# Depth of the rotating one-hot buffers in the edge-attention kernel

A Trainium2 kernel in Tile, reviewed for correctness before it was run.

## The reference

~~~python
import numpy as np
import jax
import jax.numpy as jnp
def _softmax(x, axis=-1):
    return jax.nn.softmax(x, axis=axis)
def _gelu(x):
    return jax.nn.gelu(x, approximate=True)
def _silu(x):
    return jax.nn.silu(x)
def _sigmoid(x):
    return jax.nn.sigmoid(x)
def _layernorm(x, axis=-1, eps=1e-05):
    m = jnp.mean(x, axis=axis, keepdims=True)
    v = jnp.var(x, axis=axis, keepdims=True)
    return (x - m) / jnp.sqrt(v + eps)
def _scatter_add(tgt, idx, src, axis=0):
    return tgt.at[idx].add(src)
def _segment_sum(src, seg, n):
    return jax.ops.segment_sum(src, seg, n)
kernel_name = 'mk_gnn_resnorm_d1_gnn_r8_db2771'
def setup_inputs(seed: int=0):
    np.random.seed(seed)
    _w = jnp.asarray
    def _rec_inputs():
        import jax
        import jax.numpy as jnp
        _gk = jax.random.key(seed)
        x = -0.000202 + 1 * jax.random.normal(jax.random.fold_in(_gk, 1), (6250, 128), jnp.float32)
        _s = jax.random.randint(jax.random.fold_in(_gk, 2), (100000,), 0, 6250, jnp.int32)
        _d = jax.random.randint(jax.random.fold_in(_gk, 3), (100000,), 0, 6250, jnp.int32)
        _loop = jnp.arange(6250, dtype=jnp.int32)
        src = jnp.concatenate([_s, _d, _loop])
        dst = jnp.concatenate([_d, _s, _loop])
        _o = jnp.argsort(dst, stable=True)
        src = src[_o]
        dst = dst[_o]
        edge_attr_128 = -6.47781e-05 + 0.999943 * jax.random.normal(jax.random.fold_in(_gk, 11), (206250, 128), jnp.float32)
        return (x, src, dst, edge_attr_128)
    x, src, dst, edge_attr_128 = _rec_inputs()
    def _L0_gnn_setup():
        import jax, jax.numpy as jnp
        import numpy as np
        N_NODES = 6250
        N_EDGES = 200000
        DIM_H = 128
        N_HEADS = 8
        OUT_DIM = DIM_H // N_HEADS
        key = jax.random.key(seed)
        ks = jax.random.split(key, 7)
        scale = 1.0 / np.sqrt(DIM_H)
        return {'h': jax.random.normal(ks[0], (N_NODES, DIM_H), dtype=jnp.float32), 'edge_attr': jax.random.normal(ks[1], (N_EDGES, DIM_H), dtype=jnp.float32), 'WQ': jax.random.normal(ks[2], (DIM_H, DIM_H), dtype=jnp.float32) * scale, 'WK': jax.random.normal(ks[3], (DIM_H, DIM_H), dtype=jnp.float32) * scale, 'WV': jax.random.normal(ks[4], (DIM_H, DIM_H), dtype=jnp.float32) * scale, 'WE': jax.random.normal(ks[5], (DIM_H, DIM_H), dtype=jnp.float32) * scale, 'edge_index': jax.random.randint(ks[6], (2, N_EDGES), 0, N_NODES, dtype=jnp.int64)}
    _L0_gnn_all = _L0_gnn_setup()
    _L0_gnn_in = {k: v for k, v in _L0_gnn_all.items() if k in ('WQ', 'WK', 'WV', 'WE')}
    del _L0_gnn_all
    return {'x': x, 'src': src, 'dst': dst, 'edge_attr_128': edge_attr_128, 'L0_gnn_WQ': _L0_gnn_in['WQ'], 'L0_gnn_WK': _L0_gnn_in['WK'], 'L0_gnn_WV': _L0_gnn_in['WV'], 'L0_gnn_WE': _L0_gnn_in['WE']}
def reference(x, src, dst, edge_attr_128, L0_gnn_WQ, L0_gnn_WK, L0_gnn_WV, L0_gnn_WE):
    import jax
    import jax.numpy as jnp
    def _L0_gnn_ref(h, edge_attr, WQ, WK, WV, WE, edge_index):
        import jax, jax.numpy as jnp
        import numpy as np
        N_NODES = 6250
        N_EDGES = 200000
        DIM_H = 128
        N_HEADS = 8
        OUT_DIM = DIM_H // N_HEADS
        N = h.shape[0]
        H, D = (N_HEADS, OUT_DIM)
        Qh = (h @ WQ).reshape(N, H, D)
        Kh = (h @ WK).reshape(N, H, D)
        Vh = (h @ WV).reshape(N, H, D)
        Eh = (edge_attr @ WE).reshape(-1, H, D)
        src, dst = (edge_index[0], edge_index[1])
        inv_sqrt_d = 1.0 / np.sqrt(D).astype(np.float32)
        score = jnp.einsum('ehd,ehd,ehd->eh', Kh[src], Qh[dst], Eh) * inv_sqrt_d
        score = jnp.exp(jnp.clip(score, -5.0, 5.0))
        msg = Vh[src] * score[:, :, None]
        wV = jax.ops.segment_sum(msg, dst, num_segments=N)
        Z = jax.ops.segment_sum(score, dst, num_segments=N)
        h_out = wV / (Z[:, :, None] + 1e-06)
        return h_out.reshape(N, H * D)
    edge_index = jnp.stack([src, dst])
    x = _layernorm(x + _L0_gnn_ref(x, edge_attr_128, L0_gnn_WQ, L0_gnn_WK, L0_gnn_WV, L0_gnn_WE, edge_index), axis=-1)
    return x
_drawn_inputs = setup_inputs
def setup_inputs(seed=0):
    import zlib
    import numpy as np
    out = dict(_drawn_inputs(seed))
    spreads = {}
    factors = {}
    for name, (base, spread) in spreads.items():
        noise = np.random.default_rng([zlib.crc32(name.encode()), seed]).standard_normal(out[name].shape)
        drawn = base * np.exp(spread * noise) if base else spread * noise
        out[name] = jnp.asarray(drawn.astype(out[name].dtype))
    for name, factor in factors.items():
        out[name] = (out[name] * factor).astype(out[name].dtype)
    return out
~~~

## The kernel before

This version passed the check below.

~~~python
from contextlib import ExitStack
import concourse.bass as bass
import concourse.tile as tile
from concourse import mybir
from concourse.bass import ds
from concourse._compat import with_exitstack
F32 = mybir.dt.float32
I32 = mybir.dt.int32
BF16 = mybir.dt.bfloat16
U8 = mybir.dt.uint8
AF = mybir.ActivationFunctionType
ALU = mybir.AluOpType
AX = mybir.AxisListType
P = 128
N, E, D, H, DH = 6250, 206250, 128, 8, 16
NT = (E + P - 1) // P
EPAD = NT * P
B = 4
G = 4
HW = 64
QUAD = 4
STEPS = 16
DRIFT = 24
MW = D + H
CH = 8
GB = 10
XB = 12
LOCK = XB + 4
STEP = 1
OHB = 5
TAIL = 8
LAST = NT - TAIL
QL = N // P
HEAD = 132
NG = (NT + G - 1) // G
AHEAD = 2
EB = 5
SLAG = 2
WT = 8
RC = 16
NJ = (NT + WT - 1) // WT
QW = 42
QP = 3
QROWS = QP * QW
QLOOK = 3
QREG = 16
COL0 = 24
COLP = 4
COLV = 8
RING = 4096
SUMS = 12
XT_AT = RING + P
NB = (N + P - 1) // P
def cut_batches():
    out, t = [], 0
    while t < NT:
        k = B
        if t >= NT - TAIL:
            k = 2 if NT - t > 3 else 1
        out.append(range(t, t + k))
        t += k
    return out
def column_tiles():
    return [B * b + B - 1 for b in range(COL0, LAST // B, COLP)]
def window_of(t):
    return (t // (QUAD * G), STEPS * (t // G % QUAD)) if t < LAST else (NT, HW)
def first_node(k):
    return (QUAD * k * G * N + NT // 2) // NT - DRIFT
def window_start(t):
    k, at = window_of(t)
    return (QL * P if k == NT else first_node(k)) + at
def q_built(j):
    return min(NB, (j * N // NJ + 3 * P - 1) // P)
@with_exitstack
def edge_attention(ctx: ExitStack, tc: tile.TileContext, x, xT, srcT, srcC, dstT, dstB, dst0, bnd, lo, eaT,
                   wq, wkv, we, out, kv, qtab, qs, relD):
    nc = tc.nc
    cp = ctx.enter_context(tc.tile_pool(name="const", bufs=1))
    spread = cp.tile([P, 2 * N + 2], F32, name="xT_sb")
    xT_sb = spread[:, 1:2 * N + 1].rearrange("p (n z) -> p n z", z=2)[:, :, 0]
    C0 = min(NT, HEAD)
    src_sb = [cp.tile([P, C0], I32, name="src0"), cp.tile([P, max(1, NT - C0)], I32, name="src1")]
    nc.sync.dma_start(src_sb[0], srcT[:, :C0])
    wkv_sb = cp.tile([D, 2 * D], F32, name="wkv_sb")
    nc.scalar.dma_start(wkv_sb, wkv)
    NX = 12
    cuts = [(2 * N + 2) * i // NX for i in range(NX + 1)]
    for a, b in zip(cuts, cuts[1:]):
        nc.sync.dma_start(spread[:, a:b], xT[:, a:b])
    wq_sb = cp.tile([D, D], F32, name="wq_sb")
    we_sb = cp.tile([D, D], F32, name="we_sb")
    nc.scalar.dma_start(we_sb, we)
    nc.scalar.dma_start(wq_sb, wq)
    dst_sb = cp.tile([P, NT], I32, name="dst_sb")
    rel = dst_sb.bitcast(F32)
    ones = cp.tile([P, 1], F32, name="ones")
    nc.vector.memset(ones, 1.0)
    iota_f = cp.tile([P, P], F32, name="iota_f")
    shift = cp.tile([P, 3 * P], F32, name="shift")
    ident = cp.tile([P, P], F32, name="ident")
    onehots = [cp.tile([P, HW + 2 * B * P], F32, name=f"onehot{i}") for i in range(OHB)]
    cnt_i = cp.tile([1, 1], I32, name="cnt_i")
    batches = cut_batches()
    nbat = len(batches)
    col_batches = [t // B for t in column_tiles()]
    col_half = (len(col_batches) + 1) // 2
    col_at = cp.tile([col_half, 2, P], I32, name="col_at")
    def src_col(t):
        return src_sb[0][:, t:t + 1] if t < C0 else src_sb[1][:, t - C0:t - C0 + 1]
    with ExitStack() as fast:
        ip = fast.enter_context(tc.tile_pool(name="init", bufs=1))
        nc.scalar.dma_start(dst_sb[:, :C0], dstT[:, :C0])
        lo_sb = ip.tile([P, NG], I32, name="lo_sb")
        nc.scalar.dma_start(lo_sb, lo)
        io_i = ip.tile([P, 3 * P], I32, name="io_i")
        nc.gpsimd.iota(io_i, pattern=[[1, 3 * P]], base=-P, channel_multiplier=-1)
        io2 = ip.tile([P, P], I32, name="io2")
        nc.gpsimd.iota(io2, pattern=[[1, P]], base=0, channel_multiplier=0)
        nc.vector.tensor_scalar(shift, io_i, 0, None, op0=ALU.is_equal)
        nc.vector.tensor_scalar(ident, io_i[:, P:2 * P], 0, None, op0=ALU.is_equal)
        for tl in onehots:
            nc.vector.memset(tl[:, :HW], 0.0)
            nc.vector.memset(tl[:, HW:].rearrange("p (t n) -> p t n", n=P)[:, :, HW:], 0.0)
        nc.vector.tensor_copy(iota_f, io2)
        dB_sb = [ip.tile([P, WT * P], I32, name="dB_sb", bufs=1)]
        nc.scalar.dma_start(dB_sb[0][:min(P, NJ)], dstB[:min(P, NJ)])
        bnd_c = ip.tile([P, (NJ + P - 1) // P], I32, name="bnd_c")
        nc.scalar.dma_start(bnd_c, bnd[1:].rearrange("o (g p) -> p (o g)", p=P))
        starts = ip.tile([1, NJ], I32, name="starts")
        nc.scalar.dma_start(starts, dst0)
        bnd_r = ip.tile([1, NJ], I32, name="bnd_r")
        nc.scalar.dma_start(bnd_r, bnd[:1, :NJ])
        nc.vector.tensor_tensor(starts, starts, bnd_r, op=ALU.min)
        nc.vector.tensor_scalar(starts, starts, QP, None, op0=ALU.mult)
        third = ip.tile([P, 1], I32, name="third")
        nc.gpsimd.iota(third, pattern=[[0, 1]], base=0, channel_multiplier=21846)
        nc.vector.tensor_scalar(third, third, 16, None, op0=ALU.arith_shift_right)
        node = ip.tile([P, 1], F32, name="node")
        nc.vector.tensor_copy(node, third)
        cn = ip.tile([P, 16], F32, name="cn")
        nc.vector.memset(cn, 0.0)
        counts = []
        def count(rows, cl, vals, hi):
            nc.vector.tensor_scalar(cl, vals, 0.0, float(hi), op0=ALU.max, op1=ALU.min)
            nc.vector.tensor_tensor(cl, cl, vals, op=ALU.is_equal)
            nc.vector.tensor_reduce(cn[:rows, len(counts):len(counts) + 1], cl, axis=AX.X, op=ALU.add)
            counts.append(rows)
        def from_window(i):
            a, k = i * P, min(P, NJ - i * P)
            if i == len(dB_sb):
                dB_sb.append(ip.tile([P, WT * P], I32, name="dB_sb", bufs=1))
                nc.sync.dma_start(dB_sb[i][:k], dstB[a:a + k])
            d = dB_sb[i]
            w = ip.tile([P, 1], F32, name="wq0", bufs=2)
            nc.vector.tensor_tensor(w[:k], d[:k, :1], bnd_c[:k, i:i + 1], op=ALU.min)
            r = ip.tile([P, WT * P], BF16, name="relq", bufs=1)
            nc.vector.tensor_scalar(r[:k], d[:k], w[:k], None, op0=ALU.subtract)
            nc.sync.dma_start(relD[a:a + k], r[:k])
            cl = wp.tile([P, WT * P], F32, name="clq", tag="kvst", bufs=2)
            count(k, cl[:k], r[:k], QW - 1)
        def relative(a, b):
            while a < b:
                g = a // G
                if a % G or b - a < G:
                    e = min(b, (g + 1) * G)
                    nc.vector.tensor_tensor(rel[:, a:e], dst_sb[:, a:e],
                                            lo_sb[:, g:g + 1].to_broadcast([P, e - a]), op=ALU.subtract)
                else:
                    e = b - (b - a) % G
                    k = (e - a) // G
                    nc.vector.tensor_tensor(
                        rel[:, a:e].rearrange("p (g t) -> p g t", t=G),
                        dst_sb[:, a:e].rearrange("p (g t) -> p g t", t=G),
                        lo_sb[:, g:g + k, None].to_broadcast([P, k, G]), op=ALU.subtract)
                a = e
        relative(0, C0)
        def late_loads():
            if NT > C0:
                nc.sync.dma_start(src_sb[1], srcT[:, C0:])
                nc.sync.dma_start(dst_sb[:, C0:], dstT[:, C0:])
        def count_inside():
            W = 4 * 2 * D
            for a in range(0, NT, W):
                e = min(NT, a + W)
                cl = wp.tile([P, W], F32, name="cl", tag="kvst", bufs=2)[:, :e - a]
                count(P, cl, rel[:, a:e], HW - 1)
            nc.vector.tensor_reduce(cn[:, :1], cn, axis=AX.X, op=ALU.add)
            pc = psT.tile([1, 1], F32, name="pc", tag="oT")
            nc.tensor.matmul(pc, cn[:, :1], ones, start=True, stop=True)
            nc.vector.tensor_copy(cnt_i, pc)
        gp = fast.enter_context(tc.tile_pool(name="gather", bufs=GB))
        ep = fast.enter_context(tc.tile_pool(name="edges", bufs=EB))
        wp = fast.enter_context(tc.tile_pool(name="work", bufs=3))
        sp = fast.enter_context(tc.tile_pool(name="sums", bufs=7))
        psE = fast.enter_context(tc.tile_pool(name="psE", bufs=1, space=bass.MemoryType.PSUM))
        psQ = fast.enter_context(tc.tile_pool(name="psQ", bufs=1, space=bass.MemoryType.PSUM))
        psT = fast.enter_context(tc.tile_pool(name="psT", bufs=2, space=bass.MemoryType.PSUM))
        psA = fast.enter_context(tc.tile_pool(name="psA", bufs=1, space=bass.MemoryType.PSUM))
        psP = fast.enter_context(tc.tile_pool(name="psP", bufs=2, space=bass.MemoryType.PSUM))
        psX = fast.enter_context(tc.tile_pool(name="psX", bufs=1, space=bass.MemoryType.PSUM))
        bank = psX.tile([P, HW + B * H], F32, name="bank")
        iota_p = bank[:, :HW]
        exp_p = bank[:, HW:].rearrange("p (b h) -> p b h", h=H)
        nc.vector.tensor_copy(iota_p, iota_f[:, :HW])
        agg = psA.tile([P, 2, MW], F32, name="agg")
        def pair_bank(i, name, shape):
            pool, tag = ((psE, "eps"), (psP, "pps"), (psQ, "qps"), (psP, "pps"))[i % 4]
            return pool.tile(shape, F32, name=name, tag=tag)
        KB = 4
        def table(b0):
            st = wp.tile([P, KB, 2 * D], F32, name="kvst", bufs=2)
            blocks = range(b0, min(NB, b0 + KB))
            for b in blocks:
                n = min(P, N - b * P)
                ps = pair_bank(b, "kvacc", [P, 2 * D])
                made = nc.tensor.matmul(ps[:n], xT_sb[:, b * P:b * P + n], wkv_sb,
                                        start=True, stop=True)
                if b % 2:
                    nc.vector.tensor_copy(st[:n, b - b0, :], ps[:n])
                else:
                    nc.scalar.copy(st[:n, b - b0, :], ps[:n])
            full = [b for b in blocks if (b + 1) * P <= N]
            if full:
                nc.sync.dma_start(
                    kv[b0 * P:(b0 + len(full)) * P].rearrange("(b p) f -> p b f", p=P),
                    st[:, :len(full), :])
            if len(full) < len(blocks):
                b = blocks[-1]
                nc.sync.dma_start(kv[b * P:N], st[:N - b * P, b - b0, :])
            return made
        manual = []
        xbs, stores, norms, pending, ready, finished, loaded_x = {}, [], [], [], [], [], set()
        built, qwork, loaded, regs, rels = [], [], {}, [], {}
        def q_rows(q):
            n = min(P, N - q * P)
            ps = psT.tile([P, D], F32, name="qrows", tag="oT")
            nc.tensor.matmul(ps[:n], xT_sb[:, q * P:q * P + n], wq_sb, start=True, stop=True)
            yield ps
            st = wp.tile([P, QP, D], BF16, name="qst", bufs=2)
            r1 = wp.tile([P, D], F32, name="qr1", bufs=2)
            yield nc.scalar.copy(st[:n, 0, :], ps[:n])
            yield nc.vector.tensor_tensor(r1[:n], ps[:n], st[:n, 0, :], op=ALU.subtract)
            yield nc.scalar.copy(st[:n, 1, :], r1[:n])
            yield nc.vector.tensor_tensor(st[:n, 2, :], r1[:n], st[:n, 1, :], op=ALU.subtract)
            nc.sync.dma_start(qs[q * P * QP:(q * P + n) * QP].rearrange("(p s) f -> p s f", s=QP), st[:n])
            built.append(q)
        def build_q(until, now):
            while qwork or (now and len(built) < until):
                if not qwork:
                    qwork.append(q_rows(len(built)))
                if next(qwork[0], None) is None:
                    qwork.pop()
                if not now:
                    break
        def load_q(j):
            if j >= NJ or j in loaded:
                return
            if j % QREG == 0:
                regs[:] = nc.values_load_multi_w_load_instructions(
                    starts[0:1, j:min(NJ, j + QREG)], engines=(mybir.EngineType.SP,),
                    min_val=0, max_val=(N - QW) * QP,
                    skip_runtime_bounds_check_because="starts are bounded by bnd")[1]
            loaded[j] = wp.tile([QROWS, D], BF16, name="qw", bufs=QLOOK + 2)
            nc.sync.dma_start(loaded[j], qs[ds(regs[j % QREG], QROWS), :])
        def load_rel(c):
            if c in rels or c * RC >= NT:
                return
            n = min(RC, NT - c * RC) * P
            rels[c] = wp.tile([QROWS, RC * P], BF16, name="relb", bufs=2)
            nc.sync.dma_start(rels[c][:, :n], relD.rearrange("j e -> (j e)")[None, c * RC * P:c * RC * P + n]
                              .to_broadcast([QROWS, n]))
        chunks, sums, st8, expanded = {}, {}, {}, {}
        def load_chunk(c):
            if c in chunks or c * CH >= NT:
                return
            n = min(CH, NT - c * CH) * P
            tl = ep.tile([P, CH * P], F32, name="ea")
            nc.sync.dma_start(tl[:, :n], eaT[:, c * CH * P:c * CH * P + n])
            chunks[c] = tl
        def ea_tiles(t, n):
            load_chunk(t // CH)
            j = t % CH * P
            return chunks[t // CH][:, j:j + n * P]
        def lag(b):
            return max(STEP, 12 - (b - LOCK) // 4)
        col_tiles, xT_bytes = {}, spread.bitcast(U8)
        used = [0]
        projected = []
        def columns(b, part):
            k, c = divmod(b - (COL0 - COLP - 1), COLP)
            if not 0 <= k < len(col_batches):
                return
            if k not in col_tiles:
                col_tiles[k] = wp.tile([P, P], F32, name="xcol", bufs=2)
            to = col_tiles[k].bitcast(U8)
            half = P // COLP // 2
            for j in range((2 * c + part) * half, (2 * c + part + 1) * half, COLV):
                at = nc.values_load_multi_w_load_instructions(
                    col_at[k % col_half:k % col_half + 1, k // col_half, j:j + COLV],
                    engines=(mybir.EngineType.DVE,), min_val=XT_AT, max_val=XT_AT + 8 * (N - 1) + 4,
                    skip_runtime_bounds_check_because="edges name nodes")[1]
                for i in range(0, COLV, 2):
                    both = [xT_bytes[:, ds(a - XT_AT, 8)] for a in at[i:i + 2]]
                    nc.vector.tensor_tensor(to[:, 4 * (j + i):4 * (j + i) + 8], *both, op=ALU.bitwise_or)
        def project_columns(b, g):
            if b not in col_batches:
                return
            k = col_batches.index(b)
            pk = psT.tile([P, 2 * D], F32, name="colkv", tag="oT")
            nc.tensor.matmul(pk, col_tiles.pop(k), wkv_sb, start=True, stop=True)
            projected.append((g, pk))
        def place_columns():
            while projected:
                g, pk = projected.pop()
                nc.scalar.copy(g[:, B - 1, :], pk)
        def gather(b, made=None):
            rows, f = (x, D) if b < XB else (kv, 2 * D)
            g = gp.tile([P, B, 2 * D], F32, name="kvrows")
            for i, t in enumerate(batches[b]):
                if b in col_batches and i == B - 1:
                    continue
                k = min(P, (E - t * P + 63) // 64 * 64)
                if k < P:
                    nc.vector.memset(g[k:, i, :], 0.0)
                ins = nc.gpsimd.indirect_dma_start(
                    out=g[:k, i, :f], out_offset=None, in_=rows,
                    in_offset=bass.IndirectOffsetOnAxis(ap=src_col(t)[:k], axis=0))
                if i == 0 and b >= LOCK:
                    made = expanded[b - lag(b)]
                if i == 0 and made is not None:
                    tc.add_manual_dep(ins.ins, made.ins.name,
                                      mybir.DependencyInfo(mybir.DependencyClass.Sync, mybir.DependencyReason.DATA),
                                      reason="gathers keep to TensorE's pace")
            return g
        def project(g, n):
            pt = psT.tile([P, B, P], F32, name="xtps", tag="oT")
            for i in range(n):
                nc.tensor.transpose(pt[:, i, :], g[:, i, :D], ident)
            xgT = wp.tile([P, B, P], F32, name="xgT", tag="kq", bufs=2)
            nc.scalar.copy(xgT[:, :n], pt[:, :n])
            for i in range(0, n, 2):
                k = min(2, n - i)
                pk = pair_bank(i // 2, "kvps", [P, 2, 2 * D])
                for j in range(k):
                    nc.tensor.matmul(pk[:, j, :], xgT[:, i + j, :], wkv_sb, start=True, stop=True)
                nc.scalar.copy(g[:, i:i + k, :], pk[:, :k, :])
        def together(b):
            t0 = batches[b][0]
            n = len(batches[b])
            if n == B and b + 1 < nbat and len(batches[b + 1]) == B and t0 % (2 * B) == 0:
                return [b, b + 1]
            return [] if n == B and t0 % (2 * B) else [b]
        def stage_0(b):
            group = together(b)
            if not group:
                return
            t0, n = batches[b][0], sum(len(batches[i]) for i in group)
            tl = onehots[used[0] % OHB]
            used[0] += 1
            nc.vector.tensor_tensor(tl[:, HW:].rearrange("p (t n) -> p t n", n=P)[:, :n, :HW],
                                    iota_p[:, None, :].to_broadcast([P, n, HW]),
                                    rel[:, t0:t0 + n, None].to_broadcast([P, n, HW]), op=ALU.is_equal)
            for i in group:
                st8[i] = tl, HW + (batches[i][0] - t0) * P - window_of(batches[i][0])[1], None
        def stage_0t(b):
            group = together(b)
            if not group:
                return
            t0, n = batches[b][0], sum(len(batches[i]) for i in group)
            ohT = wp.tile([QROWS, 2 * B * P], BF16, name="onehotT", bufs=3)
            e0 = t0 % RC * P
            nc.vector.tensor_scalar(ohT[:, :n * P], rels[t0 // RC][:, e0:e0 + n * P], node[:QROWS], None,
                                    op0=ALU.is_equal)
            for i in group:
                tl, at, _ = st8[i]
                k = (batches[i][0] - t0) * P
                st8[i] = (tl, at), ohT[:, k:k + len(batches[i]) * P]
        def stage_a(b, g):
            t0, n = batches[b][0], len(batches[b])
            if b < XB:
                project(g, n)
            oh, ohT = st8.pop(b)
            pq = psQ.tile([P, B * P], F32, name="qps")
            expanded[b] = nc.tensor.matmul(pq[:, :n * P], loaded[t0 // WT], ohT, start=True, stop=True)
            qT = wp.tile([P, B * P], F32, name="qT", bufs=2)
            nc.scalar.copy(qT[:, :n * P], pq[:, :n * P])
            pe = psE.tile([P, B * P], F32, name="eps")
            nc.tensor.matmul(pe[:, :n * P], we_sb, ea_tiles(t0, n), start=True, stop=True)
            st8[b] = [n, g, oh, pe, qT]
        def pairs(b):
            n, g, oh, pe, qT = st8[b]
            eq = wp.tile([P, B * P], F32, name="eq", bufs=2)
            nc.vector.tensor_tensor(eq[:, :n * P], qT[:, :n * P], pe[:, :n * P], op=ALU.mult)
            st8[b] = [n, g, oh, eq]
        def turn(b):
            n, g, oh, eq = st8[b]
            pp = psP.tile([P, B, D], F32, name="pps")
            for i in range(n):
                nc.tensor.transpose(pp[:, i, :], eq[:, i * P:i * P + P], ident)
            st8[b] = [n, g, oh, pp]
        def stage_b(b):
            n, g, oh, pp = st8[b]
            t1 = wp.tile([P, B, D], F32, name="kq", bufs=2)
            nc.vector.tensor_tensor(t1[:, :n], g[:, :n, :D], pp[:, :n], op=ALU.mult)
            fill()
            sc = wp.tile([P, B, H], F32, name="sc")
            nc.vector.tensor_reduce(sc[:, :n], t1[:, :n].rearrange("p b (h d) -> p b h d", h=H),
                                    axis=AX.X, op=ALU.add)
            fill()
            nc.vector.tensor_scalar(sc[:, :n], sc[:, :n], -20.0, 20.0, op0=ALU.max, op1=ALU.min)
            st8[b] = [n, g, oh, sc]
        def weigh(b):
            n, g, oh, sc = st8[b]
            nc.scalar.activation(exp_p[:, :n], sc[:, :n], AF.Exp, scale=0.25)
            m = wp.tile([P, B, MW], F32, name="msg")
            nc.scalar.activation(m[:, :n, D:], sc[:, :n], AF.Exp, scale=0.25)
            st8[b] = [n, g, oh, m]
        def windows(q):
            return [(k, first_node(k) - q * P) for k in range((LAST - 1) // (QUAD * G) + 1)
                    if -HW - STEPS * (QUAD - 1) < first_node(k) - q * P < P]
        def add_windows(ps, q, first, stop):
            parts = windows(q)
            for i, (k, s) in enumerate(parts):
                nc.tensor.matmul(ps, shift[:, P - s:2 * P - s], sums[k],
                                 start=first and i == 0, stop=stop and i == len(parts) - 1)
        def finish(j):
            q = 2 * j
            ps = psT.tile([P, 2, MW], F32, name="finps", tag="oT")
            for i in range(2):
                add_windows(ps[:, i], q + i, True, True)
            fin = sp.tile([P, 2, MW], F32, name="fin", bufs=2)
            nc.scalar.copy(fin, ps)
            pending.append(layernorm(nc, sp, fin, xbs.pop(q), out, q, 2, stores))
        def messages(b):
            n, g, oh, m = st8[b]
            nc.vector.tensor_tensor(
                m[:, :n, :D].rearrange("p b (h d) -> p b h d", h=H),
                g[:, :n, D:].rearrange("p b (h d) -> p b h d", h=H),
                exp_p[:, :n, :, None].to_broadcast([P, n, H, DH]), op=ALU.mult)
        def stage_c(b):
            n, g, oh, m = st8.pop(b)
            for i in range(n):
                t = batches[b][i]
                k, _ = window_of(t)
                q = t * N // NT // P
                if q % 2 == 0 and q < NB and q not in loaded_x:
                    loaded_x.add(q)
                    xbs[q] = load_x(nc, sp, x, q, min(2, NB - q))
                final = k == NT
                u = (LAST - 1) // (QUAD * G) + 1 if final else k
                if final and t == LAST:
                    add_windows(agg[:, u % 2], QL, True, False)
                tail = t == NT - 1 or window_of(t + 1)[0] != k
                nc.tensor.matmul(agg[:, u % 2], oh[0][:, oh[1] + i * P:oh[1] + i * P + P], m[:, i, :],
                                 start=not final and t % (QUAD * G) == 0, stop=tail)
                if tail and final:
                    norms.extend(pending)
                    pending.clear()
                    while norms:
                        fill()
                    norms.append(layernorm(nc, sp, agg[:, u % 2:u % 2 + 1], xbs.pop(QL), out, QL, 1, stores))
                elif tail:
                    sums[k] = sp.tile([P, MW], F32, name="sum", bufs=SUMS)
                    nc.scalar.copy(sums[k], agg[:, k % 2])
                    while len(finished) < QL // 2 and all(v <= k for v, _ in windows(2 * len(finished) + 1)):
                        ready.append(len(finished))
                        finished.append(k)
        gathered = {b: gather(b) for b in range(2)}
        for b0 in range(0, NB, KB):
            made = table(b0)
            if b0 == 2 * KB:
                load_chunk(0)
            for b in range(len(gathered), min(XB, nbat)):
                if (b - 2 if b < 5 else b) * KB > b0:
                    break
                gathered[b] = gather(b, made=made)
        assert len(gathered) == min(XB, nbat)
        from_window(0)
        build_q(q_built(QLOOK + 2), True)
        nc.sync.dma_start(col_at, srcC.rearrange("(h p) e -> p h e", h=2))
        nc.vector.tensor_scalar(col_at, col_at, 8, XT_AT + 4, op0=ALU.mult, op1=ALU.add)
        second = col_at.rearrange("p h (c s) -> p h c s", s=2)[:, :, :, 1]
        nc.vector.tensor_scalar(second, second, 4, None, op0=ALU.subtract)
        load_rel(0)
        for j in range(QLOOK):
            load_q(j)
        def fill():
            if qwork:
                build_q(0, False)
            elif norms and next(norms[0], None) is None:
                norms.pop(0)
        held = []
        for b in range(nbat + 4):
            if b >= XB and not manual:
                manual.append(fast.enter_context(tc.manual_schedule()))
            held += [(b + SLAG, store) for store in stores]
            stores.clear()
            if held and (held[0][0] <= b or b >= nbat):
                held.pop(0)[1]()
            if b < nbat:
                load_chunk(batches[b][0] // CH + EB - 3)
                load_rel(batches[b][0] // RC + 1)
                load_q(batches[b][0] // WT + QLOOK)
                g = gathered.pop(b) if b in gathered else gather(b)
                if b == min(XB, nbat - 1):
                    late_loads()
                if b == min(XB + 8, nbat - 1):
                    relative(C0, NT)
                if b == 14:
                    from_window(1)
                if b == 0:
                    for i in range(AHEAD):
                        stage_0(i)
                        stage_0t(i)
                if b > 0:
                    turn(b - 1)
                stage_a(b, g)
            elif b == nbat:
                turn(b - 1)
            place_columns()
            norms.extend(pending)
            pending.clear()
            for j in ready:
                finish(j)
            ready.clear()
            columns(b, 0)
            if 0 <= b - 2 < nbat:
                stage_b(b - 2)
            if 0 <= b - 3 < nbat:
                messages(b - 3)
            fill()
            if b + AHEAD < nbat:
                stage_0(b + AHEAD)
                fill()
                stage_0t(b + AHEAD)
            columns(b, 1)
            if b < nbat:
                pairs(b)
            if 0 <= b - 2 < nbat:
                weigh(b - 2)
            if 0 <= b - 3 < nbat:
                stage_c(b - 3)
            fill()
            if b < nbat:
                project_columns(b, g)
                build_q(q_built(min(NJ - 1, batches[b][0] // WT + QLOOK + 2)), True)
                if not qwork and len(built) < q_built(
                        min(NJ - 1, batches[min(nbat - 1, b + 3)][0] // WT + QLOOK + 2)):
                    qwork.append(q_rows(len(built)))
                    next(qwork[0])
            if b == min(60, nbat):
                count_inside()
            if b == min(80, nbat + 1):
                inside = nc.values_load(cnt_i[0:1, 0:1], min_val=0, max_val=2 * EPAD,
                                        skip_runtime_bounds_check_because="two counts of EPAD edges")
        while norms:
            fill()
        for store in [f for _, f in held] + stores:
            store()
    with tc.If(inside != 2 * E):
        any_order(tc, x, xT_sb, srcT, dstT, eaT, wq_sb, we_sb, iota_f, out, kv, qtab)
@with_exitstack
def any_order(ctx, tc, x, xT_sb, srcT, dstT, eaT, wq_sb, we_sb, iota_f, out, kv, qtab):
    nc = tc.nc
    ap = ctx.enter_context(tc.tile_pool(name="any", bufs=1))
    lp = ctx.enter_context(tc.tile_pool(name="anyl", bufs=2))
    ps1 = ctx.enter_context(tc.tile_pool(name="anyps", bufs=2, space=bass.MemoryType.PSUM))
    for b in range(NB):
        n = min(P, N - b * P)
        ps = ps1.tile([P, D], F32, name="qtps")
        nc.tensor.matmul(ps[:n], xT_sb[:, b * P:b * P + n], wq_sb, start=True, stop=True)
        st = lp.tile([P, D], F32, name="qts")
        nc.scalar.copy(st[:n], ps[:n])
        nc.sync.dma_start(qtab[b * P:b * P + n], st[:n])
    acc = ap.tile([P, NB, MW], F32, name="acc")
    nc.vector.memset(acc, 0.0)
    with tc.For_i(0, NT, 1) as t:
        ea = lp.tile([P, P], F32, name="aea")
        nc.sync.dma_start(ea, eaT[:, ds(t * P, P)])
        si = lp.tile([P, 1], I32, name="asi")
        nc.sync.dma_start(si, srcT[:, ds(t, 1)])
        di = lp.tile([P, 1], I32, name="adi")
        nc.sync.dma_start(di, dstT[:, ds(t, 1)])
        df = lp.tile([P, 1], F32, name="adf")
        nc.vector.tensor_copy(df, di)
        qi = lp.tile([P, 1], I32, name="aqi")
        nc.vector.tensor_scalar(qi, df, 0.0, None, op0=ALU.max)
        g = lp.tile([P, 2 * D], F32, name="ag")
        nc.gpsimd.indirect_dma_start(out=g[:], out_offset=None, in_=kv,
                                     in_offset=bass.IndirectOffsetOnAxis(ap=si[:, 0:1], axis=0))
        gq = lp.tile([P, D], F32, name="agq")
        nc.gpsimd.indirect_dma_start(out=gq[:], out_offset=None, in_=qtab,
                                     in_offset=bass.IndirectOffsetOnAxis(ap=qi[:, 0:1], axis=0))
        pe = ps1.tile([P, D], F32, name="aeps")
        nc.tensor.matmul(pe, ea, we_sb, start=True, stop=True)
        nc.vector.tensor_tensor(gq, gq, g[:, :D], op=ALU.mult)
        nc.vector.tensor_tensor(gq, gq, pe, op=ALU.mult)
        sc = lp.tile([P, H], F32, name="asc")
        nc.vector.tensor_reduce(sc, gq.rearrange("p (h d) -> p h d", h=H), axis=AX.X, op=ALU.add)
        nc.vector.tensor_scalar(sc, sc, -20.0, 20.0, op0=ALU.max, op1=ALU.min)
        m = lp.tile([P, MW], F32, name="amsg")
        nc.scalar.activation(m[:, D:], sc, AF.Exp, scale=0.25)
        nc.vector.tensor_tensor(m[:, :D].rearrange("p (h d) -> p h d", h=H),
                                g[:, D:].rearrange("p (h d) -> p h d", h=H),
                                m[:, D:, None].to_broadcast([P, H, DH]), op=ALU.mult)
        dq = lp.tile([P, NB], F32, name="adq")
        nc.vector.tensor_scalar(dq, iota_f[:, :NB], -float(P), df, op0=ALU.mult, op1=ALU.add)
        oh = lp.tile([P, NB, P], F32, name="aoh", bufs=1)
        nc.vector.tensor_tensor(oh, iota_f[:, None, :].to_broadcast([P, NB, P]),
                                dq[:, :, None].to_broadcast([P, NB, P]), op=ALU.is_equal)
        for b0 in range(0, NB, 3):
            k = min(3, NB - b0)
            pa = ps1.tile([P, 3, MW], F32, name="aagg")
            for b in range(k):
                nc.tensor.matmul(pa[:, b, :], oh[:, b0 + b, :], m, start=True, stop=True)
            nc.vector.tensor_tensor(acc[:, b0:b0 + k, :], acc[:, b0:b0 + k, :], pa[:, :k, :], op=ALU.add)
    for b in range(NB):
        stores = []
        for _ in layernorm(nc, lp, acc[:, b:b + 1, :], load_x(nc, lp, x, b, 1), out, b, 1, stores):
            pass
        stores[0]()
def load_x(nc, sp, x, q, k):
    n = min(P, N - q * P)
    xb = sp.tile([P, k, D], F32, name="xb", bufs=2)
    nc.sync.dma_start(xb[:n], x[q * P:q * P + (k - 1) * P + n].rearrange("(b p) f -> p b f", p=n))
    return xb
def layernorm(nc, sp, agg, xb, out, q, k, stores):
    n = min(P, N - q * P)
    def new(name, *w):
        return sp.tile([P, k, *w], F32, name=name, bufs=2)
    rz, h, st, mv, v, y, vh, w = (new(*a) for a in (
        ("rz", H), ("h", D), ("st", 6), ("mv", 2), ("v", 1), ("y", 1), ("vh", 1), ("w", 1)))
    vec = nc.vector
    yield vec.tensor_scalar(rz[:n], agg[:n, :, D:], 1e-6, None, op0=ALU.add)
    yield vec.reciprocal(rz[:n], rz[:n])
    yield vec.tensor_tensor(h[:n].rearrange("p b (h d) -> p b h d", h=H),
                            agg[:n, :, :D].rearrange("p b (h d) -> p b h d", h=H),
                            rz[:n, :, :, None].to_broadcast([n, k, H, DH]), op=ALU.mult)
    yield vec.tensor_tensor(h[:n], h[:n], xb[:n], op=ALU.add)
    for i in range(k):
        yield vec.bn_stats(st[:n, i], h[:n, i])
    for i in range(k):
        yield vec.bn_aggr(mv[:n, i], st[:n, i])
    yield vec.tensor_scalar(v[:n], mv[:n, :, 1:2], 1e-5, None, op0=ALU.add)
    yield vec.tensor_scalar(y[:n].bitcast(I32), v[:n].bitcast(I32), -0.5, float(0x5F3759DF),
                            op0=ALU.mult, op1=ALU.add)
    yield vec.tensor_scalar(vh[:n], v[:n], -0.5, None, op0=ALU.mult)
    for _ in range(3):
        yield vec.tensor_tensor(w[:n], y[:n], y[:n], op=ALU.mult)
        yield vec.tensor_tensor(w[:n], w[:n], vh[:n], op=ALU.mult)
        yield vec.scalar_tensor_tensor(y[:n], w[:n], 1.5, y[:n], op0=ALU.add, op1=ALU.mult)
    for i in range(k):
        yield vec.tensor_scalar(h[:n, i], h[:n, i], mv[:n, i, 0:1], y[:n, i], op0=ALU.subtract, op1=ALU.mult)
    stores.append(lambda: nc.sync.dma_start(
        out[q * P:q * P + (k - 1) * P + n].rearrange("(b p) f -> p b f", p=n), h[:n]))
def kernel(x, src, dst, edge_attr_128, L0_gnn_WQ, L0_gnn_WK, L0_gnn_WV, L0_gnn_WE):
    import numpy as np
    import concourse.bacc as bacc
    from concourse.bass_utils import run_bass_kernel_spmd
    x = np.ascontiguousarray(x)
    src, dst, ea = np.asarray(src), np.asarray(dst), np.asarray(edge_attr_128)
    xT = np.zeros((D, 2 * N + 2), x.dtype)
    xT[:, 1:2 * N + 1:2] = x.T
    srcT = np.zeros(EPAD, src.dtype)
    srcT[:E] = src
    dstT = np.full(EPAD, -1, dst.dtype)
    dstT[:E] = dst
    eaT = np.zeros((D, EPAD), ea.dtype)
    eaT[:, :E] = ea.T
    arrays = {
        "x": x,
        "xT": xT,
        "srcT": np.ascontiguousarray(srcT.reshape(NT, P).T),
        "srcC": np.ascontiguousarray(srcT.reshape(NT, P)[(column_tiles() + [0])[:(len(column_tiles()) + 1) // 2 * 2]]),
        "dstT": np.ascontiguousarray(dstT.reshape(NT, P).T),
        "dstB": np.concatenate([dstT, np.full(NJ * WT * P - EPAD, -1, dst.dtype)]).reshape(NJ, WT * P),
        "dst0": np.ascontiguousarray(dstT[None, ::WT * P]),
        "bnd": np.broadcast_to(
            np.array([min(N, P * q_built(j)) - QW for j in range((NJ + P - 1) // P * P)], np.int32),
            (2, (NJ + P - 1) // P * P)).copy(),
        "lo": np.ascontiguousarray(np.broadcast_to(
            np.array([window_start(g * G) for g in range(NG)], np.int32), (P, NG))),
        "eaT": eaT,
        "wq": np.ascontiguousarray(L0_gnn_WQ),
        "wkv": np.ascontiguousarray(np.concatenate([np.asarray(L0_gnn_WK), np.asarray(L0_gnn_WV)], 1)),
        "we": np.ascontiguousarray(L0_gnn_WE),
    }
    nc = bacc.Bacc("TRN2", target_bir_lowering=False, num_devices=1, dynamic_dma_scratch_size=RING)
    args = {k: nc.dram_tensor(k, a.shape, mybir.dt.from_np(a.dtype), kind="ExternalInput").ap()
            for k, a in arrays.items()}
    args["out"] = nc.dram_tensor("out", (N, D), F32, kind="ExternalOutput").ap()
    args["kv"] = nc.dram_tensor("kv", (N, 2 * D), F32, kind="Internal").ap()
    args["qs"] = nc.dram_tensor("qs", (N * QP, D), BF16, kind="Internal").ap()
    args["relD"] = nc.dram_tensor("relD", (NJ, WT * P), BF16, kind="Internal").ap()
    args["qtab"] = nc.dram_tensor("qtab", (N, D), F32, kind="Internal").ap()
    with tile.TileContext(nc) as tc:
        edge_attention(tc, **args)
    r = run_bass_kernel_spmd(nc, [arrays], core_ids=[0])
    return r.results[0]["out"]
~~~

## The change

The kernel compares each edge's window-relative destination with a row of indices to build one-hot matrices, and TensorE uses these to sum messages per node. The one-hots live in a ring of preset constant tiles, one for every pair of batches. The change makes the ring one tile deeper, so that VectorE can write a later pair's one-hot while aggregation matmuls still read earlier ones. The arithmetic and the order of work stay the same.

~~~diff
--- before.py
+++ after.py
@@ -26,9 +26,9 @@
 GB = 10
 XB = 12
 LOCK = XB + 4
 STEP = 1
-OHB = 5
+OHB = 6
 TAIL = 8
 LAST = NT - TAIL
 QL = N // P
 HEAD = 132
~~~

## The check

The check is the build for the chip, then a run in the instruction-level simulator with its race detector on. The run must end, and the outputs must be finite and agree with the reference within bounds. The ways it can end:

A. it passes
B. a data race: two accesses to the same memory (SBUF, PSUM or DRAM) that nothing orders, a PSUM bank conflict among them
C. a semaphore race: a wait that different increments can meet, or an increment or clear that is not ordered with a wait and can change what the wait sees
D. deadlock or hang: instructions wait on each other for ever, whether the build finds the cycle, the simulator stops, or the run times out
E. NaN or inf turns up in an output or on the way
F. wrong values: finite, but they differ from the reference by more than the check allows
G. a read of memory that was never written or still holds another tile's data, or an access out of bounds
H. the build refuses the kernel: no space, an operand or instruction that the hardware rules do not allow, or a check of the builder such as low-precision accumulation
I. the chip stops the program with an error

## The review, before the run

`OHB` is used in two places: `onehots = [cp.tile([P, HW + 2 * B * P], F32, name=f"onehot{i}") for i in range(OHB)]` and `tl = onehots[used[0] % OHB]`. The risks are therefore the ring's reuse, its preset zeros, and space.

**Ring reuse.** `stage_0` writes only the `:HW` columns of each 128-wide slot, for a pair of batches. `stage_c` reads the tile through `oh[0][:, oh[1] + i * P:oh[1] + i * P + P]`. `st8` carries the tile object itself, so the reader names the same tile as its writer. Tile tracks the write-after-read when a buffer comes round again. A sixth buffer moves that reuse one pair later, so it adds no wait and no cycle. Safe.

**Preset zeros.** The read window starts up to 64 columns before the slot and relies on zeros in the leading `HW` columns and in each slot's upper half. `for tl in onehots:` memsets both regions in every tile, so the sixth is covered. No unwritten read.

**PSUM, semaphores, numerics.** No PSUM tile, DMA count, matmul flag or value changes. `spread` is still the first tile of the first pool, and `XT_AT = RING + P` does not depend on `OHB`.

**SBUF space.** This place deserves the least trust. Each one-hot tile is (64 + 1024) × 4 = 4352 bytes per partition. The const pool stays open throughout, and all the `fast` pools are open together. The count below is in bytes per partition, with each tile rounded up to 32.

- const without one-hots: `spread` 50016, `src0` 544, `src1` 5920, `dst_sb` 6464 (NT = 1612), three weight tiles 2048, `iota_f` 512, `shift` 1536, `ident` 512, `col_at` 1024, `ones` and `cnt_i` 64. Sum 68640.
- one-hots: 21760 for five, 26112 for six.
- init: `dB_sb` 4096, `relq` 2048, `lo_sb` 1632, `io_i` 1536, `io2` 512, `starts` and `bnd_r` 1664, small tiles 224. Sum 11712.
- gather: 10 × 4096 = 40960.
- edges: 5 × 4096 = 20480.
- work: `kvst` 8192, `relb` 8192, `msg` 6528, `onehotT` 6144, `kq` 4096, `qT` 4096, `eq` 4096, `qst` 1536, `qw` 1280, `qr1` 1024, `xcol` 1024, `sc` 384. Sum 46592.
- sums: `sum` 12 × 544 = 6528, `fin` 2176, `xb` 2048, layernorm tiles 2624. Sum 13376.

The total with five tiles is 223520. With six it is 227872.

The Trainium skill's SBUF page gives 224 KiB active per partition on trn2, less the DMA-descriptor scratch. Here the scratch is set by `dynamic_dma_scratch_size=RING`, which is 4096. That leaves 229376 − 4096 = 225280 bytes. `XT_AT = RING + P` suggests the first tile starts a further 128 bytes up, which would leave 225152.

The earlier version fits with about 1.6 KiB to spare. The new tile needs 4352, so the demand exceeds the space by about 2.6 to 2.7 KiB.

**Can the count be too high?** It would have to be over by more than 2.5 KiB. The large tags are certain: `kvst` is shared by `table`, `clq` and `cl`, and `kq` is shared by `xgT` and `t1`; both are already counted once. Rounding adds only a few hundred bytes in all. No `fast` pool closes before the end of the main loop, so nothing can overlap in time. The `any_order` pools open only after `fast` closes, so they do not add to this peak. The remaining way to fit is for the scratch ring not to be deducted, which contradicts both the skill page and `XT_AT`.

The expected failure is pool allocation running out of SBUF while the kernel is built, before any instruction is simulated.

Chances: A 6%, B 0.5%, C 0.5%, D 1%, E 0.5%, F 0.5%, G 0.5%, H 90%, I 0.5%.

Forecast: H.

## The result

The version was refused by the build.

~~~text
ValueError: Not enough space for pool "sums" with 13.0625 kb per partition, max_allocated=0 in MemoryType.SB. There was 10.375 kb per partition left
  Pool allocated at kernel.py:194
  line 697, in kernel: edge_attention(tc, **args)
~~~

## The repair

A later version passed the same check. Against the failing version:

~~~diff
--- before.py
+++ after.py
@@ -27,7 +27,7 @@
 XB = 12
 LOCK = XB + 4
 STEP = 1
-OHB = 6
+OHB = 5
 TAIL = 8
 LAST = NT - TAIL
 QL = N // P
@@ -345,11 +345,10 @@
                     nc.tensor.matmul(pk[:, j, :], xgT[:, i + j, :], wkv_sb, start=True, stop=True)
                 nc.scalar.copy(g[:, i:i + k, :], pk[:, :k, :])
         def together(b):
-            t0 = batches[b][0]
-            n = len(batches[b])
-            if n == B and b + 1 < nbat and len(batches[b + 1]) == B and t0 % (2 * B) == 0:
-                return [b, b + 1]
-            return [] if n == B and t0 % (2 * B) else [b]
+            first = LAST // B
+            if (b - first if b >= first else b) % 2:
+                return []
+            return [i for i in (b, b + 1) if i < nbat and (i < first) == (b < first)]
         def stage_0(b):
             group = together(b)
             if not group:
~~~

## Which parts matter

Each of these was run through the same check:

- only the part of the repair at lines 30 to 30 (from `OHB = 6`) of the failing version: passed the check
- only the part of the repair at lines 348 to 352 (from `t0 = batches[b][0]`) of the failing version: was refused by the build, as before

## Why

The fault is the line `OHB = 6`. `OHB` sizes `onehots = [cp.tile([P, HW + 2 * B * P], F32, name=f"onehot{i}") for i in range(OHB)]`. Each tile has 64 + 2 × 4 × 128 = 1088 columns of fp32, which is 4352 bytes, or 4.25 KiB, on every partition. The names carry the index, so each tile is a slot of its own in a pool with `bufs=1`. Six tiles take 26112 bytes where five took 21760.

That pool, `const`, stays open for the whole kernel. The SBUF pools `init`, `gather`, `edges`, `work` and `sums` are entered on the `fast` stack in that order. None closes before the main loop ends, so all their space is needed at once. `sums` is the last SBUF pool opened on that stack, so it is the one that finds too little left.

The message can be checked by hand. In `sums`, twelve `sum` tiles of 544 bytes make 6528, `fin` 2176, `xb` 2048, and the layernorm tiles 2624. That is 13376 bytes, exactly the 13.0625 kb in the message. The tool had 10.375 kb left, so the kernel was 2.6875 KiB short.

Without the sixth tile, 10.375 + 4.25 = 14.625 KiB would have been left for 13.0625. The version before therefore fitted with 1.5625 KiB to spare. A 4.25 KiB tile cannot go into that gap. The build stopped while it was allocating, and nothing was simulated.

The part of the repair that matters is `OHB = 5`. Run alone, it passed. It is a real cure for the refusal, since it removes the demand, but it does so by giving up the deeper ring.

The new body of `together` has nothing to do with the refusal. Run alone, it was refused as before, because it allocates no tile and changes no tile's shape. It changes how the short batches at the end share a one-hot tile. The full batches are 0 to 400 and `first` is 1604 // 4 = 401. The tail batches 401 to 405 hold 2, 2, 2, 1 and 1 tiles. The old code gave each of these five batches its own turn of the ring. The new code groups them as (401, 402), (403, 404) and (405), which makes three turns and two fewer `stage_0` writes.

The evidence leaves three things open. The tool does not print the total space. A hand count of the other pools, 214496 bytes, plus the 10624 left implies about 225120, which is 32 bytes from the review's lower figure. No run shows whether a sixth buffer would behave correctly or save time if it fitted. Keeping six by shrinking another pool by at least 2.6875 KiB is not run.

## On a chip

No program was produced, so nothing reaches a chip, but the limit is real and not a checker's rule of style. The Trainium skill's SBUF page gives 224 KiB of active memory per partition less the DMA-descriptor scratch. By the hand count the six-tile demand of 227872 bytes is below 229376 but exceeds what remains after the 4096-byte scratch set by `RING`, so forcing it in would overlap that scratch; this last step is inferred and not run.

## The review in hindsight

The review was right. The step that decided it was adding up every SBUF pool open at the same time, with tags and `bufs`. It then set the old margin of "about 1.6 KiB" against the new tile: "The new tile needs 4352". Its sum for `sums`, 13376 bytes, matches the tool's 13.0625 kb exactly, and its whole count agrees with the tool's shortfall of 2752 bytes to within 32 bytes on its tighter limit.

There is one small flaw. It compared a grand total with the limit and did not walk the pools in opening order, so it did not say which allocation would fail. The code showed that: `sums` is the last SBUF pool entered on `fast`.

Its finding that the deeper ring is safe for reuse and for the preset zeros was not tested, because the build stopped first.

## What to carry to other kernels

When a change raises a buffer count, multiply the tile's bytes per partition by the increase and compare that with the space still free, not with the whole SBUF. Add up every pool open at the same moment, and set the sum against the active size less the DMA scratch. In a kernel this full, one extra constant tile of 4.25 KiB is enough, and the message may name an unchanged pool, here the last SBUF pool opened on the `fast` stack.
